# A change to a kernel

A Trainium2 kernel in Tile for eight cores. Each change is traced through the code before it is run; then its result is given, and at the end why.

## The inputs

From the reference program:

~~~python
kernel_name = 'mk_sandwich_d1_jaxref_r4_0dc602'
_drawn_inputs = setup_float32
def setup_float32(seed: int=0):
    np.random.seed(seed)
    _w = jnp.asarray
    def _L0_attn_setup():
        import jax, jax.numpy as jnp
        import numpy as np
        D_MODEL = 256
        NUM_HEADS = 16
        D_K = D_MODEL // NUM_HEADS
        B, S = (4, 512)
        key = jax.random.key(0)
        k1, k2, k3 = jax.random.split(key, 3)
        x = jax.random.normal(k1, (B, S, D_MODEL), dtype=jnp.float32)
        w_qkv = jax.random.normal(k2, (3, NUM_HEADS, D_K, D_MODEL), dtype=jnp.float32) / np.sqrt(D_MODEL)
        w_o = jax.random.normal(k3, (D_MODEL, D_MODEL), dtype=jnp.float32) / np.sqrt(D_MODEL)
        return {'x': x, 'w_qkv': w_qkv, 'w_o': w_o}
    _L0_attn_in = _L0_attn_setup()
    def _L0_ffn_setup():
        import jax, jax.numpy as jnp
        import numpy as np
        D_MODEL, D_FF, RANK = (256, 1024, 64)
        B, S = (4, 1024)
        key = jax.random.key(0)
        ks = jax.random.split(key, 7)
        return {'x': jax.random.normal(ks[0], (B, S, D_MODEL), dtype=jnp.float32), 'U1': jax.random.normal(ks[1], (D_MODEL, RANK), dtype=jnp.float32) * 0.02, 'V1': jax.random.normal(ks[2], (RANK, D_FF), dtype=jnp.float32) * 0.02, 'b1': jnp.zeros((D_FF,), dtype=jnp.float32), 'U2': jax.random.normal(ks[3], (D_FF, RANK), dtype=jnp.float32) * 0.02, 'V2': jax.random.normal(ks[4], (RANK, D_MODEL), dtype=jnp.float32) * 0.02, 'b2': jnp.zeros((D_MODEL,), dtype=jnp.float32)}
    _L0_ffn_in = _L0_ffn_setup()
    _d = {'L0_attn_x': _L0_attn_in['x'], 'L0_attn_w_qkv': _L0_attn_in['w_qkv'], 'L0_attn_w_o': _L0_attn_in['w_o'], 'L0_ffn_U1': _L0_ffn_in['U1'], 'L0_ffn_V1': _L0_ffn_in['V1'], 'L0_ffn_b1': _L0_ffn_in['b1'], 'L0_ffn_U2': _L0_ffn_in['U2'], 'L0_ffn_V2': _L0_ffn_in['V2'], 'L0_ffn_b2': _L0_ffn_in['b2']}
    _x0 = _d['L0_attn_x']
    _d['L0_attn_x'] = jax.random.normal(jax.random.fold_in(jax.random.key(0), 1), (8, 1024, 256), dtype=_x0.dtype)
    del _x0
    return _d
def setup_float32(seed=0):
    import zlib
    import numpy as np
    out = dict(_drawn_inputs(seed))
    spreads = {'L0_ffn_b1': (0.0, 0.1), 'L0_ffn_b2': (0.0, 0.1)}
    factors = {'L0_ffn_U1': 3.59, 'L0_ffn_V1': 3.605}
    for name, (base, spread) in spreads.items():
        noise = np.random.default_rng([zlib.crc32(name.encode()), seed]).standard_normal(out[name].shape)
        drawn = base * np.exp(spread * noise) if base else spread * noise
        out[name] = jnp.asarray(drawn.astype(out[name].dtype))
    for name, factor in factors.items():
        out[name] = (out[name] * factor).astype(out[name].dtype)
    return out
def setup_inputs():
    return {k: jnp.asarray(v).astype(jnp.bfloat16) for k, v in setup_float32(0).items()}
~~~

## The kernel

This version passes the check below.

~~~python
from concourse import mybir
import concourse.bass as bass
from concourse.masks import make_identity
FP = mybir.dt.float32
BF = mybir.dt.bfloat16
AF = mybir.ActivationFunctionType
ALU = mybir.AluOpType
EPS = 1e-5
NCH = 4
CW = 256
def input_shard_spec():
    return {"L0_attn_x": (("core_a", "core_b", "hbm"), None, None)}
def kernel(tc, ins, outs):
    nc = tc.nc
    out = outs[0]
    x_d = ins["L0_attn_x"][0].rearrange("(c t p) m -> c p t m", c=NCH, p=128)
    wqkv_d = ins["L0_attn_w_qkv"].rearrange("q h k m -> (q h k) m").rearrange("(r p) m -> p r m", p=128)
    with tc.sbuf_pool(name="const", bufs=1) as cp, \
         tc.sbuf_pool(name="work", bufs=2) as wp, \
         tc.sbuf_pool(name="ptp", bufs=8) as ptp, \
         tc.psum_pool(name="scp", bufs=3) as scp, \
         tc.psum_pool(name="avp", bufs=1) as avp, \
         tc.psum_pool(name="msp", bufs=1) as msp:
        msb = msp.tile([128, 2, 256], FP, name="msb")
        msn = [0]
        def ms(dt=FP):
            msn[0] += 1
            h = msb[:, msn[0] % 2, :]
            return h if dt == FP else h.bitcast(dt).rearrange("p (a b) -> p a b", a=2)
        xs = [cp.tile([128, 2, 256], BF, name=f"x{c}") for c in range(NCH)]
        wq_sb = cp.tile([128, 6, 256], BF, name="wq_sb")
        wo_sb = cp.tile([128, 2, 256], BF, name="wo_sb")
        u1 = cp.tile([128, 2, 64], BF, name="u1")
        v1 = cp.tile([65, 1024], BF, name="v1")
        u2 = cp.tile([128, 8, 64], BF, name="u2")
        v2 = cp.tile([65, 256], BF, name="v2")
        nc.sync.dma_start(out=xs[0][:], in_=x_d[0])
        nc.scalar.dma_start(out=wq_sb[:], in_=wqkv_d)
        for c in range(1, NCH):
            nc.sync.dma_start(out=xs[c][:], in_=x_d[c])
        nc.sync.dma_start(out=wo_sb[:], in_=ins["L0_attn_w_o"].rearrange("(r p) d -> p r d", p=128))
        nc.sync.dma_start(out=u1[:], in_=ins["L0_ffn_U1"].rearrange("(c p) r -> p c r", p=128))
        nc.sync.dma_start(out=v1[0:64, :], in_=ins["L0_ffn_V1"][:, :])
        nc.sync.dma_start(out=v1[64:65, :], in_=ins["L0_ffn_b1"][:].unsqueeze(0))
        nc.sync.dma_start(out=u2[:], in_=ins["L0_ffn_U2"].rearrange("(c p) r -> p c r", p=128))
        nc.sync.dma_start(out=v2[0:64, :], in_=ins["L0_ffn_V2"][:, :])
        nc.sync.dma_start(out=v2[64:65, :], in_=ins["L0_ffn_b2"][:].unsqueeze(0))
        warm = cp.tile([128, 512], BF, name="warm")
        nc.vector.memset(warm[:], 0.0)
        ident = cp.tile([128, 128], BF, name="ident")
        make_identity(nc, ident[:])
        nhalf = cp.tile([128, 2], FP, name="nhalf")
        nc.gpsimd.memset(nhalf[:], -0.5)
        par = cp.tile([128, 2], FP, name="par")
        wT = cp.tile([128, 3, 2, 256], BF, name="wT")
        woT = cp.tile([128, 2, 256], BF, name="woT")
        va = cp.tile([128, 8, 16, 17], BF, name="va")
        xT = [cp.tile([128, 2, CW], BF, name=f"xT{c}") for c in range(NCH)]
        qs = [cp.tile([128, 2, CW], BF, name=f"qs{c}") for c in range(NCH)]
        qp2 = [cp.tile([128, 2, 8, CW], BF, name=f"qp{c}") for c in range(2)]
        qp = [qp2[c % 2] for c in range(NCH)]
        kT = [cp.tile([128, 2, CW], BF, name=f"kT{c}") for c in range(NCH)]
        x1 = [cp.tile([128, 2, 256], FP, name=f"x1_{c}") for c in range(NCH)]
        nmr = [cp.tile([128, 2], FP, name=f"nmr{c}") for c in range(NCH)]
        res = [cp.tile([128, 2, 256], BF, name=f"res{c}") for c in range(NCH)]
        pT1 = [cp.tile([65, CW], BF, name=f"pT1_{c}") for c in range(NCH)]
        qf = [cp.tile([65, CW], BF, name=f"qf_{c}") for c in range(NCH)]
        every = [cp.tile([128, 8, 512], BF, name=f"ev{c}") for c in range(NCH)]
        nc.vector.memset(qp[0][:], 0.0)
        nc.gpsimd.memset(va[:, :, :, 16:17], 1.0)
        nc.gpsimd.memset(qp[1][:], 0.0)
        for c in range(NCH):
            nc.gpsimd.memset(pT1[c][64:65, :], 1.0)
            nc.gpsimd.memset(qf[c][64:65, :], 1.0)
        def stats(src, tag):
            st = wp.tile([128, 2, 6], FP, name="st" + tag)
            mv = wp.tile([128, 2, 2], FP, name="mv" + tag)
            ve = wp.tile([128, 2], FP, name="ve" + tag)
            rs = wp.tile([128, 2], FP, name="rs" + tag)
            for t in range(2):
                nc.vector.bn_stats(st[:, t, :], src[t])
            for t in range(2):
                nc.vector.bn_aggr(mv[:, t, :], st[:, t, :])
            nc.vector.tensor_scalar(ve[:], mv[:, :, 1], EPS, None, op0=ALU.add)
            nc.gpsimd.tensor_tensor(rs[:], ve[:], nhalf[:], op=ALU.pow)
            return mv, rs
        def ln_T(src, dst, tag):
            mv, rs = stats(src, tag)
            yield 2
            xn = wp.tile([128, 2, 256], BF, name="xn" + tag)
            for t in range(2):
                nc.vector.tensor_scalar(xn[:, t, :], src[t], mv[:, t, 0:1], rs[:, t:t + 1],
                                        op0=ALU.subtract, op1=ALU.mult)
            yield 1
            ps = ms(BF)
            for mc in range(2):
                for t in range(2):
                    nc.tensor.transpose(ps[:, mc, t * 128:(t + 1) * 128], xn[:, t, mc * 128:(mc + 1) * 128], ident[:])
            nc.vector.tensor_copy(dst[:], ps)
            yield 2
        def wtrans(i):
            ps = scp.tile([128, 2, 1024], BF, name="sc")
            for r in range(2):
                for mc in range(2):
                    nc.tensor.transpose(ps[:, 0, mc * 256 + r * 128:mc * 256 + r * 128 + 128],
                                        wq_sb[:, 2 * i + r, mc * 128:(mc + 1) * 128], ident[:])
            dst = wT[:, i, :, :].rearrange("p c d -> p (c d)")
            if i == 1:
                nc.scalar.copy(dst, ps[:, 0, 0:512])
            else:
                nc.vector.tensor_copy(dst, ps[:, 0, 0:512])
        def pad(c):
            for s in range(4):
                for b in range(2):
                    nc.vector.tensor_scalar(qp[c][32 * s:32 * s + 32, :, 2 * s + b, :], qs[c][32 * s:32 * s + 32, :, :],
                                            par[32 * s:32 * s + 32, b:b + 1], None, op0=ALU.mult)
                if s % 2 == 1:
                    yield 1
        def prep(c):
            yield from ln_T([xs[c][:, t, :] for t in range(2)], xT[c], "a")
            big = scp.tile([128, 4, CW], FP, name="sc") if c == 0 else None
            for qk, dst in ((0, qs[c]), (1, kT[c])):
                for T in range(2):
                    ps = big[:, qk * 2 + T, :] if c == 0 else ms()
                    for mc in range(2):
                        nc.tensor.matmul(ps, lhsT=wT[:, qk, mc, T * 128:(T + 1) * 128],
                                         rhs=xT[c][:, mc, :], start=(mc == 0), stop=(mc == 1))
                    if c == 0 and qk == 1:
                        nc.scalar.copy(dst[:, T, :], ps)
                    else:
                        nc.vector.tensor_copy(dst[:, T, :], ps)
                    yield 1
                if qk == 0:
                    yield from pad(c)
            for t in range(2):
                ps = ms()
                for mc in range(2):
                    nc.tensor.matmul(ps, lhsT=xT[c][:, mc, t * 128:(t + 1) * 128], rhs=wT[:, 2, mc, :],
                                     start=(mc == 0), stop=(mc == 1))
                nc.vector.tensor_copy(va[:, 2 * c + t, :, 0:16], ps.rearrange("p (h d) -> p h d", d=16))
                yield 1
        def wo_prep():
            for r in range(2):
                ps = ms(BF)[:, :, 0:128]
                for dc in range(2):
                    nc.tensor.transpose(ps[:, dc, :], wo_sb[:, r, dc * 128:(dc + 1) * 128], ident[:])
                nc.vector.tensor_copy(woT[:, :, r * 128:(r + 1) * 128], ps)
                yield 1
        units = []
        for c in range(NCH):
            for T in range(2):
                units.append((c, T, None, 2 * c + 1))
                for kb in [2 * c] + list(range(2 * c)):
                    for hf in range(2):
                        units.append((c, T, hf, kb))
        N = len(units)
        first_of = {}
        for n, (c, T, hf, kb) in enumerate(units):
            first_of.setdefault((c, T), n)
        last_of = {(c, T): n for n, (c, T, hf, kb) in enumerate(units)}
        st_sc, st_pt, st_av, st_at = {}, {}, {}, {}
        def S(n):
            c, T, hf, kb = units[n]
            sc = scp.tile([128, 1024], FP, name="sc")
            st_sc[n] = sc
            kk = kT[kb // 2][:, T, (kb % 2) * 128:(kb % 2) * 128 + 128]
            for b in range(2):
                rhs = qp[c][:, T, 4 * b:4 * b + 4, 128:] if hf is None else qp[c][:, T, 4 * hf + 2 * b:4 * hf + 2 * b + 2, :]
                nc.tensor.matmul(sc[:, b * 512:(b + 1) * 512], lhsT=kk, rhs=rhs, start=True, stop=True)
        def E(n):
            c, T, hf, kb = units[n]
            sc = st_sc.pop(n)
            pt = ptp.tile([128, 1024], BF, name="pt")
            st_pt[n] = pt
            nc.scalar.activation(pt[:], sc[:], AF.Exp, scale=0.25)
            if kb >= 2 * c:
                v = pt[:].rearrange("p (h q) -> p h q", h=8 if hf is None else 4)[:, :, 0:128]
                nc.gpsimd.affine_select(out=v, in_=v, pattern=[[0, 8 if hf is None else 4], [1, 128]],
                                        base=0, channel_multiplier=-1, compare_op=ALU.is_ge, fill=0.0)
        def A(n):
            c, T, hf, kb = units[n]
            pt = st_pt.pop(n)
            first = n == first_of[c, T]
            last = n == last_of[c, T]
            if first:
                st_av[c, T] = avp.tile([128, 2, 8, 17], FP, name="av")
            av = st_av[c, T]
            heads = range(8) if hf is None else range(4 * hf, 4 * hf + 4)
            for t in ([1] if hf is None else [0, 1]):
                for j, hh in enumerate(heads):
                    blk = pt[:, j * 128:(j + 1) * 128] if hf is None else pt[:, j * 256 + t * 128:j * 256 + t * 128 + 128]
                    nc.tensor.matmul(av[:, t, hh, :], lhsT=blk, rhs=va[:, kb, T * 8 + hh, :],
                                     start=(first and j == 0), stop=last, skip_group_check=True)
            if last:
                if T == 0:
                    st_at[c] = wp.tile([128, 2, 256], BF, name="at")
                rc = wp.tile([128, 2, 8], FP, name="rc")
                nc.vector.reciprocal(rc[:], av[:, :, :, 16])
                nc.vector.tensor_tensor(st_at[c][:, :, T * 128:(T + 1) * 128].rearrange("p t (h d) -> p t h d", d=16), av[:, :, :, 0:16],
                                        rc[:].unsqueeze(3).to_broadcast([128, 2, 8, 16]), op=ALU.mult)
                if T == 1:
                    add(post(c), 2)
        def post(c):
            at = st_at[c]
            aT = wp.tile([128, 2, CW], BF, name="aT")
            ps = ms(BF)
            for dc in range(2):
                for t in range(2):
                    nc.tensor.transpose(ps[:, dc, t * 128:(t + 1) * 128], at[:, t, dc * 128:(dc + 1) * 128], ident[:])
            nc.vector.tensor_copy(aT[:], ps)
            yield 2
            po = []
            for t in range(2):
                ps = ms()
                po.append(ps)
                for dc in range(2):
                    nc.tensor.matmul(ps, lhsT=aT[:, dc, t * 128:(t + 1) * 128], rhs=woT[:, dc, :],
                                     start=(dc == 0), stop=(dc == 1))
            mv, rs = stats(po, "b")
            yield ("hold", 2)
            for t in range(2):
                nc.vector.scalar_tensor_tensor(x1[c][:, t, :], po[t], rs[:, t:t + 1], xs[c][:, t, :], op0=ALU.mult, op1=ALU.add)
            nc.vector.scalar_tensor_tensor(nmr[c][:], mv[:, :, 0], -1.0, rs[:], op0=ALU.mult, op1=ALU.mult)
            yield 1
            hT = wp.tile([128, 2, CW], BF, name="hT")
            yield from ln_T([x1[c][:, t, :] for t in range(2)], hT, "c")
            pp = ms()[0:64, :]
            for mc in range(2):
                nc.tensor.matmul(pp, lhsT=u1[:, mc, :], rhs=hT[:, mc, :], start=(mc == 0), stop=(mc == 1))
            nc.vector.tensor_copy(pT1[c][0:64, :], pp)
            yield 1
        gst = {}
        def ffn_h(c, hf):
            if hf == 0:
                gst[c] = wp.tile([128, 8, CW], BF, name="gs")
            ph = scp.tile([128, 4, CW], FP, name="sc")
            for f in range(4):
                ff = hf * 4 + f
                nc.tensor.matmul(ph[:, f, :], lhsT=v1[:, ff * 128:(ff + 1) * 128], rhs=pT1[c][:], start=True, stop=True)
            nc.scalar.activation(gst[c][:, hf * 4:hf * 4 + 4, :], ph[:], AF.Gelu_apprx_tanh)
        def ffn_o(c):
            gs = gst[c]
            pq = ms()[0:64, :]
            for f in range(8):
                nc.tensor.matmul(pq, lhsT=u2[:, f, :], rhs=gs[:, f, :], start=(f == 0), stop=(f == 7))
            nc.vector.tensor_copy(qf[c][0:64, :], pq)
            yield 2
            pf = []
            for t in range(2):
                ps = ms()
                pf.append(ps)
                nc.tensor.matmul(ps, lhsT=qf[c][:, t * 128:(t + 1) * 128], rhs=v2[:], start=True, stop=True)
            mv, rs = stats(pf, "d")
            yield ("hold", 2)
            cst = wp.tile([128, 2], FP, name="cst")
            nc.vector.tensor_tensor(cst[:], mv[:, :, 0], rs[:], op=ALU.mult)
            nc.vector.tensor_tensor(cst[:], nmr[c][:], cst[:], op=ALU.subtract)
            ft = wp.tile([128, 2, 256], FP, name="ft")
            for t in range(2):
                nc.vector.scalar_tensor_tensor(ft[:, t, :], pf[t], rs[:, t:t + 1], x1[c][:, t, :], op0=ALU.mult, op1=ALU.add)
            for t in range(2):
                nc.vector.tensor_scalar(res[c][:, t, :], ft[:, t, :], cst[:, t:t + 1], None, op0=ALU.add)
            yield 1
        bg = []
        now = [0]
        held = []
        def add(gen, d=0, front=False):
            e = [now[0] + d, gen]
            bg.insert(0, e) if front else bg.append(e)
            return e
        def advance(e):
            try:
                r = next(e[1])
            except StopIteration:
                if e in bg:
                    bg.remove(e)
                return False
            if isinstance(r, tuple):
                held.append(e)
                r = r[1]
            e[0] = now[0] + r
            return True
        def step(force=False):
            if held:
                if force or held[0][0] <= now[0]:
                    advance(held.pop())
                return
            for e in list(bg):
                if force or e[0] <= now[0]:
                    if advance(e):
                        if e in bg:
                            bg.remove(e)
                            bg.append(e)
                        return
        def finish(e):
            while held:
                advance(held.pop())
            while advance(e):
                while held:
                    advance(held.pop())
        with tc.manual_schedule(engines={mybir.EngineType.PE, mybir.EngineType.Activation, mybir.EngineType.DVE}):
            nc.vector.tensor_reduce(par[:], ident[:].rearrange("p (s b d) -> p b s d", b=2, d=16), op=ALU.add, axis=mybir.AxisListType.XY)
            wps = scp.tile([128, 512], FP, name="sc")
            for _ in range(10):
                nc.tensor.matmul(wps[:], lhsT=warm[:, 0:128], rhs=warm[:], start=True, stop=True)
            p0 = [0, prep(0)]
            advance(p0)
            advance(p0)
            for i in range(3):
                wtrans(i)
            finish(p0)
            pe = {1: add(prep(1))}
            step()
            S(0)
            S(1)
            queue = []
            ready_av = 0
            for n in range(N):
                now[0] = n
                if n + 2 < N:
                    if units[n + 2][0] != units[n + 1][0]:
                        finish(pe[units[n + 2][0]])
                    S(n + 2)
                E(n)
                queue.append(n)
                k = 0
                while queue and queue[0] <= n - 2 and k < 2:
                    m = queue[0]
                    if m == first_of[units[m][0], units[m][1]] and n < ready_av:
                        break
                    A(queue.pop(0))
                    k += 1
                    if m == last_of[units[m][0], units[m][1]]:
                        ready_av = n + 2
                c = units[n][0]
                if n == first_of[c, 0] and c + 1 < NCH:
                    if c + 1 not in pe:
                        pe[c + 1] = add(prep(c + 1), 0, True)
                    if c == 0:
                        add(wo_prep(), 8)
                step()
                if c == 0:
                    step()
            while queue:
                A(queue.pop(0))
            tasks = [(cc_, hf) for cc_ in range(NCH - 1) for hf in range(2)]
            for k in range(len(tasks)):
                step(True)
                step(True)
                ffn_h(*tasks[k])
                if tasks[k][1] == 1:
                    add(ffn_o(tasks[k][0]))
            while bg:
                step(True)
            for hf in range(2):
                ffn_h(NCH - 1, hf)
            finish(add(ffn_o(NCH - 1)))
        with tc.collective(replica_groups=[list(range(8))], shared_outs=[e[:] for e in every], sems=4) as cc:
            for c in range(NCH):
                cc.remote_dma_broadcast_einops(every[c][:], res[c][:].rearrange("p t m -> p (t m)"), remote_sem=cc.sems[c], repeat="R p f -> S p R f")
            for c in range(NCH):
                cc.wait_inc(cc.sems[c], 16, acquire=[every[c][:]])
        od = out.rearrange("r (c t p) m -> c p r t m", c=NCH, p=128)
        for c in range(NCH):
            ev = every[c][:].rearrange("p r (t m) -> p r t m", t=2)
            for t in range(2):
                eng = nc.sync if t == 0 else nc.scalar
                eng.dma_start(out=od[c][:, :, t, :], in_=ev[:, :, t, :])
~~~

## The check

Each version is built for the chip and then run in the instruction-level simulator with its race detector on. The run must end, and the outputs must be finite and agree with the reference within bounds. A version can fail by a data race, a semaphore race, a deadlock, NaN or inf, wrong values, a read of memory that it has not written, or a refusal by the build. The simulator fills memory that was never written with NaN and refuses most reads of bytes that still belong to an earlier tile. Tile gives a tile its slot at its first write; tiles of one tag take their slots in the order in which the code first writes them, while other ready work may be reordered; a deadlock over slots is found when the kernel is built. The race detector takes semaphore waits and drains, with what follows from them, as order. Queue order serves between TensorE's matmuls and transposes, except in the row-tile case below; on another engine it does not order a compute instruction's write after an earlier compute instruction's read, whatever the distance. It also counts as data races, when nothing orders them, two engines on one PSUM bank and 32-partition quadrant, reads included; two matmuls from different row tiles of one tiling mode into one bank and quadrant; and two Pool instructions in which different Q7 cores both read or both write the same 16 partitions, the cores being counted from each operand's start partition. A wait on an engine's compute instruction covers its earlier compute instructions. Most reads of SBUF or PSUM bytes last written under another tensor's name are refused, padding included.

## Change 1, to the kernel above

~~~diff
--- before.py
+++ after.py
@@ -21,12 +21,9 @@
          tc.psum_pool(name="scp", bufs=3) as scp, \
          tc.psum_pool(name="avp", bufs=1) as avp, \
          tc.psum_pool(name="msp", bufs=1) as msp:
-        msb = msp.tile([128, 2, 256], FP, name="msb")
-        msn = [0]
         def ms(dt=FP):
-            msn[0] += 1
-            h = msb[:, msn[0] % 2, :]
-            return h if dt == FP else h.bitcast(dt).rearrange("p (a b) -> p a b", a=2)
+            t = msp.tile([128, 512], FP, name="ms")
+            return t[:] if dt == FP else t[:, 0:256].bitcast(dt)
         xs = [cp.tile([128, 2, 256], BF, name=f"x{c}") for c in range(NCH)]
         wq_sb = cp.tile([128, 6, 256], BF, name="wq_sb")
         wo_sb = cp.tile([128, 2, 256], BF, name="wo_sb")
@@ -46,11 +43,8 @@
         nc.sync.dma_start(out=v2[0:64, :], in_=ins["L0_ffn_V2"][:, :])
         nc.sync.dma_start(out=v2[64:65, :], in_=ins["L0_ffn_b2"][:].unsqueeze(0))
         warm = cp.tile([128, 512], BF, name="warm")
-        nc.vector.memset(warm[:], 0.0)
         ident = cp.tile([128, 128], BF, name="ident")
-        make_identity(nc, ident[:])
         nhalf = cp.tile([128, 2], FP, name="nhalf")
-        nc.gpsimd.memset(nhalf[:], -0.5)
         par = cp.tile([128, 2], FP, name="par")
         wT = cp.tile([128, 3, 2, 256], BF, name="wT")
         woT = cp.tile([128, 2, 256], BF, name="woT")
@@ -61,43 +55,42 @@
         qp = [qp2[c % 2] for c in range(NCH)]
         kT = [cp.tile([128, 2, CW], BF, name=f"kT{c}") for c in range(NCH)]
         x1 = [cp.tile([128, 2, 256], FP, name=f"x1_{c}") for c in range(NCH)]
-        nmr = [cp.tile([128, 2], FP, name=f"nmr{c}") for c in range(NCH)]
-        res = [cp.tile([128, 2, 256], BF, name=f"res{c}") for c in range(NCH)]
-        pT1 = [cp.tile([65, CW], BF, name=f"pT1_{c}") for c in range(NCH)]
-        qf = [cp.tile([65, CW], BF, name=f"qf_{c}") for c in range(NCH)]
-        every = [cp.tile([128, 8, 512], BF, name=f"ev{c}") for c in range(NCH)]
-        nc.vector.memset(qp[0][:], 0.0)
-        nc.gpsimd.memset(va[:, :, :, 16:17], 1.0)
-        nc.gpsimd.memset(qp[1][:], 0.0)
-        for c in range(NCH):
-            nc.gpsimd.memset(pT1[c][64:65, :], 1.0)
-            nc.gpsimd.memset(qf[c][64:65, :], 1.0)
+        nmr = [cp.tile([128, 2], FP, name=f"nmr{c}") for c in range(5)]
+        res = [cp.tile([128, 2, 256], BF, name=f"res{c}") for c in range(5)]
+        pT1 = [cp.tile([65, CW], BF, name=f"pT1_{c}") for c in range(5)]
+        qf = [cp.tile([65, CW], BF, name=f"qf_{c}") for c in range(5)]
+        every = [cp.tile([128, 8, 512 if c < 3 else 256], BF, name=f"ev{c}") for c in range(5)]
         def stats(src, tag):
+            k = len(src)
             st = wp.tile([128, 2, 6], FP, name="st" + tag)
             mv = wp.tile([128, 2, 2], FP, name="mv" + tag)
             ve = wp.tile([128, 2], FP, name="ve" + tag)
             rs = wp.tile([128, 2], FP, name="rs" + tag)
-            for t in range(2):
+            for t in range(k):
                 nc.vector.bn_stats(st[:, t, :], src[t])
-            for t in range(2):
+            for t in range(k):
                 nc.vector.bn_aggr(mv[:, t, :], st[:, t, :])
-            nc.vector.tensor_scalar(ve[:], mv[:, :, 1], EPS, None, op0=ALU.add)
-            nc.gpsimd.tensor_tensor(rs[:], ve[:], nhalf[:], op=ALU.pow)
+            nc.vector.tensor_scalar(ve[:, 0:k], mv[:, 0:k, 1], EPS, None, op0=ALU.add)
+            nc.gpsimd.tensor_tensor(rs[:, 0:k], ve[:, 0:k], nhalf[:, 0:k], op=ALU.pow)
             return mv, rs
         def ln_T(src, dst, tag):
+            k = len(src)
             mv, rs = stats(src, tag)
             yield 2
             xn = wp.tile([128, 2, 256], BF, name="xn" + tag)
-            for t in range(2):
+            for t in range(k):
                 nc.vector.tensor_scalar(xn[:, t, :], src[t], mv[:, t, 0:1], rs[:, t:t + 1],
                                         op0=ALU.subtract, op1=ALU.mult)
             yield 1
-            ps = ms(BF)
+            to_T([xn[:, t, :] for t in range(k)], dst)
+            yield 2
+        def to_T(src, dst):
+            k = len(src)
+            ps = ms(BF)[:, 0:256 * k].rearrange("p (a q) -> p a q", a=2)
             for mc in range(2):
-                for t in range(2):
-                    nc.tensor.transpose(ps[:, mc, t * 128:(t + 1) * 128], xn[:, t, mc * 128:(mc + 1) * 128], ident[:])
-            nc.vector.tensor_copy(dst[:], ps)
-            yield 2
+                for t in range(k):
+                    nc.tensor.transpose(ps[:, mc, t * 128:(t + 1) * 128], src[t][:, mc * 128:(mc + 1) * 128], ident[:])
+            nc.vector.tensor_copy(dst, ps)
         def wtrans(i):
             ps = scp.tile([128, 2, 1024], BF, name="sc")
             for r in range(2):
@@ -105,161 +98,163 @@
                     nc.tensor.transpose(ps[:, 0, mc * 256 + r * 128:mc * 256 + r * 128 + 128],
                                         wq_sb[:, 2 * i + r, mc * 128:(mc + 1) * 128], ident[:])
             dst = wT[:, i, :, :].rearrange("p c d -> p (c d)")
-            if i == 1:
-                nc.scalar.copy(dst, ps[:, 0, 0:512])
-            else:
-                nc.vector.tensor_copy(dst, ps[:, 0, 0:512])
-        def pad(c):
-            for s in range(4):
-                for b in range(2):
-                    nc.vector.tensor_scalar(qp[c][32 * s:32 * s + 32, :, 2 * s + b, :], qs[c][32 * s:32 * s + 32, :, :],
-                                            par[32 * s:32 * s + 32, b:b + 1], None, op0=ALU.mult)
-                if s % 2 == 1:
-                    yield 1
+            (nc.vector.tensor_copy if i == 2 else nc.scalar.copy)(dst, ps[:, 0, 0:512])
+        def pad_op(eng, c, s_, b, T):
+            eng.tensor_scalar(qp[c][32 * s_:32 * s_ + 32, T, 2 * s_ + b, :], qs[c][32 * s_:32 * s_ + 32, T, :],
+                              par[32 * s_:32 * s_ + 32, b:b + 1], None, op0=ALU.mult)
         def prep(c):
             yield from ln_T([xs[c][:, t, :] for t in range(2)], xT[c], "a")
-            big = scp.tile([128, 4, CW], FP, name="sc") if c == 0 else None
+            big = scp.tile([128, 2, 2, CW], FP, name="sc")
             for qk, dst in ((0, qs[c]), (1, kT[c])):
                 for T in range(2):
-                    ps = big[:, qk * 2 + T, :] if c == 0 else ms()
                     for mc in range(2):
-                        nc.tensor.matmul(ps, lhsT=wT[:, qk, mc, T * 128:(T + 1) * 128],
+                        nc.tensor.matmul(big[:, qk, T, :], lhsT=wT[:, qk, mc, T * 128:(T + 1) * 128],
                                          rhs=xT[c][:, mc, :], start=(mc == 0), stop=(mc == 1))
-                    if c == 0 and qk == 1:
-                        nc.scalar.copy(dst[:, T, :], ps)
+                if c == 0 and qk == 1:
+                    for T in range(2):
+                        nc.scalar.copy(dst[:, T, :], big[:, qk, T, :])
+                elif c == 0:
+                    nc.vector.tensor_copy(dst[:, 0, :], big[:, qk, 0, :])
+                    nc.scalar.copy(dst[:, 1, :], big[:, qk, 1, :])
+                else:
+                    nc.vector.tensor_copy(dst[:], big[:, qk, :, :])
+                yield 1
+                if qk == 0:
+                    if c == 0:
+                        for s_ in range(4):
+                            for b in range(2):
+                                pad_op(nc.vector, c, s_, b, 0)
+                                pad_op(nc.gpsimd, c, s_, b, 1)
                     else:
-                        nc.vector.tensor_copy(dst[:, T, :], ps)
+                        for s_ in range(4):
+                            for b in range(2):
+                                pad_op(nc.vector if s_ < 2 else nc.gpsimd, c, s_, b, slice(0, 2))
                     yield 1
-                if qk == 0:
-                    yield from pad(c)
+            ps = ms().rearrange("p (t d) -> p t d", t=2)
             for t in range(2):
-                ps = ms()
                 for mc in range(2):
-                    nc.tensor.matmul(ps, lhsT=xT[c][:, mc, t * 128:(t + 1) * 128], rhs=wT[:, 2, mc, :],
+                    nc.tensor.matmul(ps[:, t, :], lhsT=xT[c][:, mc, t * 128:(t + 1) * 128], rhs=wT[:, 2, mc, :],
                                      start=(mc == 0), stop=(mc == 1))
-                nc.vector.tensor_copy(va[:, 2 * c + t, :, 0:16], ps.rearrange("p (h d) -> p h d", d=16))
-                yield 1
+            nc.vector.tensor_copy(va[:, 2 * c:2 * c + 2, :, 0:16], ps.rearrange("p t (h d) -> p t h d", d=16))
+            yield 2
         def wo_prep():
+            ps = ms(BF).rearrange("p (a b) -> p a b", a=2)
             for r in range(2):
-                ps = ms(BF)[:, :, 0:128]
                 for dc in range(2):
-                    nc.tensor.transpose(ps[:, dc, :], wo_sb[:, r, dc * 128:(dc + 1) * 128], ident[:])
-                nc.vector.tensor_copy(woT[:, :, r * 128:(r + 1) * 128], ps)
-                yield 1
+                    nc.tensor.transpose(ps[:, dc, r * 128:(r + 1) * 128], wo_sb[:, r, dc * 128:(dc + 1) * 128], ident[:])
+            nc.vector.tensor_copy(woT[:], ps)
+            yield 2
         units = []
-        for c in range(NCH):
-            for T in range(2):
-                units.append((c, T, None, 2 * c + 1))
-                for kb in [2 * c] + list(range(2 * c)):
-                    for hf in range(2):
-                        units.append((c, T, hf, kb))
+        for i in range(8):
+            units += [(i, 0, i), (i, 1, i)] + [(i, T, kb) for T in range(2) for kb in range(i)]
         N = len(units)
-        first_of = {}
-        for n, (c, T, hf, kb) in enumerate(units):
-            first_of.setdefault((c, T), n)
-        last_of = {(c, T): n for n, (c, T, hf, kb) in enumerate(units)}
+        first_of, last_of = {}, {}
+        for n, u in enumerate(units):
+            first_of.setdefault(u[0], n)
+            last_of[u[0]] = n
+        pieces = [(0, 1), (2, 3), (4, 5), (6,), (7,)]
+        piece_of = {i: k for k, p in enumerate(pieces) for i in p}
         st_sc, st_pt, st_av, st_at = {}, {}, {}, {}
         def S(n):
-            c, T, hf, kb = units[n]
-            sc = scp.tile([128, 1024], FP, name="sc")
+            i, T, kb = units[n]
+            sc = scp.tile([128, 8, 128], FP, name="sc")
             st_sc[n] = sc
             kk = kT[kb // 2][:, T, (kb % 2) * 128:(kb % 2) * 128 + 128]
             for b in range(2):
-                rhs = qp[c][:, T, 4 * b:4 * b + 4, 128:] if hf is None else qp[c][:, T, 4 * hf + 2 * b:4 * hf + 2 * b + 2, :]
-                nc.tensor.matmul(sc[:, b * 512:(b + 1) * 512], lhsT=kk, rhs=rhs, start=True, stop=True)
+                nc.tensor.matmul(sc[:, 4 * b:4 * b + 4, :], lhsT=kk, rhs=qp[i // 2][:, T, 4 * b:4 * b + 4, (i % 2) * 128:(i % 2) * 128 + 128],
+                                 start=True, stop=True)
         def E(n):
-            c, T, hf, kb = units[n]
+            i, T, kb = units[n]
             sc = st_sc.pop(n)
-            pt = ptp.tile([128, 1024], BF, name="pt")
+            pt = ptp.tile([128, 8, 128], BF, name="pt")
             st_pt[n] = pt
             nc.scalar.activation(pt[:], sc[:], AF.Exp, scale=0.25)
-            if kb >= 2 * c:
-                v = pt[:].rearrange("p (h q) -> p h q", h=8 if hf is None else 4)[:, :, 0:128]
-                nc.gpsimd.affine_select(out=v, in_=v, pattern=[[0, 8 if hf is None else 4], [1, 128]],
+            if kb == i:
+                nc.gpsimd.affine_select(out=pt[:], in_=pt[:], pattern=[[0, 8], [1, 128]],
                                         base=0, channel_multiplier=-1, compare_op=ALU.is_ge, fill=0.0)
         def A(n):
-            c, T, hf, kb = units[n]
+            i, T, kb = units[n]
             pt = st_pt.pop(n)
-            first = n == first_of[c, T]
-            last = n == last_of[c, T]
+            first, last = n == first_of[i], n == last_of[i]
             if first:
-                st_av[c, T] = avp.tile([128, 2, 8, 17], FP, name="av")
-            av = st_av[c, T]
-            heads = range(8) if hf is None else range(4 * hf, 4 * hf + 4)
-            for t in ([1] if hf is None else [0, 1]):
-                for j, hh in enumerate(heads):
-                    blk = pt[:, j * 128:(j + 1) * 128] if hf is None else pt[:, j * 256 + t * 128:j * 256 + t * 128 + 128]
-                    nc.tensor.matmul(av[:, t, hh, :], lhsT=blk, rhs=va[:, kb, T * 8 + hh, :],
-                                     start=(first and j == 0), stop=last, skip_group_check=True)
+                st_av[i] = avp.tile([128, 16, 17], FP, name="av")
+            av = st_av[i]
+            for hh in range(8):
+                nc.tensor.matmul(av[:, T * 8 + hh, :], lhsT=pt[:, hh, :], rhs=va[:, kb, T * 8 + hh, :],
+                                 start=(first and hh == 0), stop=last, skip_group_check=True)
             if last:
-                if T == 0:
-                    st_at[c] = wp.tile([128, 2, 256], BF, name="at")
-                rc = wp.tile([128, 2, 8], FP, name="rc")
-                nc.vector.reciprocal(rc[:], av[:, :, :, 16])
-                nc.vector.tensor_tensor(st_at[c][:, :, T * 128:(T + 1) * 128].rearrange("p t (h d) -> p t h d", d=16), av[:, :, :, 0:16],
-                                        rc[:].unsqueeze(3).to_broadcast([128, 2, 8, 16]), op=ALU.mult)
-                if T == 1:
-                    add(post(c), 2)
-        def post(c):
-            at = st_at[c]
+                p = piece_of[i]
+                t = pieces[p].index(i)
+                if t == 0:
+                    st_at[p] = wp.tile([128, 2, 256], BF, name="at")
+                rc = wp.tile([128, 16], FP, name="rc")
+                nc.vector.reciprocal(rc[:], av[:, :, 16])
+                nc.vector.tensor_tensor(st_at[p][:, t, :].rearrange("p (h d) -> p h d", d=16), av[:, :, 0:16],
+                                        rc[:].unsqueeze(2).to_broadcast([128, 16, 16]), op=ALU.mult)
+                if t == len(pieces[p]) - 1:
+                    add(post(p), 2)
+        def tok(tile_list, p):
+            return [tile_list[i // 2][:, i % 2, :] for i in pieces[p]]
+        def post(p):
+            k = len(pieces[p])
+            W = 128 * k
+            at = st_at[p]
             aT = wp.tile([128, 2, CW], BF, name="aT")
-            ps = ms(BF)
-            for dc in range(2):
-                for t in range(2):
-                    nc.tensor.transpose(ps[:, dc, t * 128:(t + 1) * 128], at[:, t, dc * 128:(dc + 1) * 128], ident[:])
-            nc.vector.tensor_copy(aT[:], ps)
-            yield 2
-            po = []
-            for t in range(2):
-                ps = ms()
-                po.append(ps)
+            to_T([at[:, t, :] for t in range(k)], aT[:, :, 0:W])
+            yield 2
+            ps = ms().rearrange("p (t m) -> p t m", t=2)
+            for t in range(k):
                 for dc in range(2):
-                    nc.tensor.matmul(ps, lhsT=aT[:, dc, t * 128:(t + 1) * 128], rhs=woT[:, dc, :],
+                    nc.tensor.matmul(ps[:, t, :], lhsT=aT[:, dc, t * 128:(t + 1) * 128], rhs=woT[:, dc, :],
                                      start=(dc == 0), stop=(dc == 1))
-            mv, rs = stats(po, "b")
+            mv, rs = stats([ps[:, t, :] for t in range(k)], "b")
             yield ("hold", 2)
-            for t in range(2):
-                nc.vector.scalar_tensor_tensor(x1[c][:, t, :], po[t], rs[:, t:t + 1], xs[c][:, t, :], op0=ALU.mult, op1=ALU.add)
-            nc.vector.scalar_tensor_tensor(nmr[c][:], mv[:, :, 0], -1.0, rs[:], op0=ALU.mult, op1=ALU.mult)
+            xr, x1r = tok(xs, p), tok(x1, p)
+            for t in range(k):
+                nc.vector.scalar_tensor_tensor(x1r[t], ps[:, t, :], rs[:, t:t + 1], xr[t], op0=ALU.mult, op1=ALU.add)
+            nc.vector.scalar_tensor_tensor(nmr[p][:, 0:k], mv[:, 0:k, 0], -1.0, rs[:, 0:k], op0=ALU.mult, op1=ALU.mult)
             yield 1
             hT = wp.tile([128, 2, CW], BF, name="hT")
-            yield from ln_T([x1[c][:, t, :] for t in range(2)], hT, "c")
-            pp = ms()[0:64, :]
+            yield from ln_T(x1r, hT[:, :, 0:W], "c")
+            pp = ms()[0:64, 0:W]
             for mc in range(2):
-                nc.tensor.matmul(pp, lhsT=u1[:, mc, :], rhs=hT[:, mc, :], start=(mc == 0), stop=(mc == 1))
-            nc.vector.tensor_copy(pT1[c][0:64, :], pp)
+                nc.tensor.matmul(pp, lhsT=u1[:, mc, :], rhs=hT[:, mc, 0:W], start=(mc == 0), stop=(mc == 1))
+            nc.vector.tensor_copy(pT1[p][0:64, 0:W], pp)
             yield 1
         gst = {}
-        def ffn_h(c, hf):
-            if hf == 0:
-                gst[c] = wp.tile([128, 8, CW], BF, name="gs")
-            ph = scp.tile([128, 4, CW], FP, name="sc")
-            for f in range(4):
-                ff = hf * 4 + f
-                nc.tensor.matmul(ph[:, f, :], lhsT=v1[:, ff * 128:(ff + 1) * 128], rhs=pT1[c][:], start=True, stop=True)
-            nc.scalar.activation(gst[c][:, hf * 4:hf * 4 + 4, :], ph[:], AF.Gelu_apprx_tanh)
-        def ffn_o(c):
-            gs = gst[c]
-            pq = ms()[0:64, :]
+        def ffn_h(p):
+            k = len(pieces[p])
+            W = 128 * k
+            gst[p] = wp.tile([128, 8, CW], BF, name="gs")
+            for hf in range(k):
+                ph = scp.tile([128, 8 // k, W], FP, name="sc")
+                for f in range(8 // k):
+                    ff = hf * (8 // k) + f
+                    nc.tensor.matmul(ph[:, f, :], lhsT=v1[:, ff * 128:(ff + 1) * 128], rhs=pT1[p][:, 0:W], start=True, stop=True)
+                nc.scalar.activation(gst[p][:, hf * (8 // k):(hf + 1) * (8 // k), 0:W], ph[:], AF.Gelu_apprx_tanh)
+        def ffn_o(p):
+            k = len(pieces[p])
+            W = 128 * k
+            gs = gst[p]
+            pq = ms()[0:64, 0:W]
             for f in range(8):
-                nc.tensor.matmul(pq, lhsT=u2[:, f, :], rhs=gs[:, f, :], start=(f == 0), stop=(f == 7))
-            nc.vector.tensor_copy(qf[c][0:64, :], pq)
-            yield 2
-            pf = []
-            for t in range(2):
-                ps = ms()
-                pf.append(ps)
-                nc.tensor.matmul(ps, lhsT=qf[c][:, t * 128:(t + 1) * 128], rhs=v2[:], start=True, stop=True)
-            mv, rs = stats(pf, "d")
+                nc.tensor.matmul(pq, lhsT=u2[:, f, :], rhs=gs[:, f, 0:W], start=(f == 0), stop=(f == 7))
+            nc.vector.tensor_copy(qf[p][0:64, 0:W], pq)
+            yield 2
+            ps = ms().rearrange("p (t m) -> p t m", t=2)
+            for t in range(k):
+                nc.tensor.matmul(ps[:, t, :], lhsT=qf[p][:, t * 128:(t + 1) * 128], rhs=v2[:], start=True, stop=True)
+            mv, rs = stats([ps[:, t, :] for t in range(k)], "d")
             yield ("hold", 2)
             cst = wp.tile([128, 2], FP, name="cst")
-            nc.vector.tensor_tensor(cst[:], mv[:, :, 0], rs[:], op=ALU.mult)
-            nc.vector.tensor_tensor(cst[:], nmr[c][:], cst[:], op=ALU.subtract)
+            nc.vector.tensor_tensor(cst[:, 0:k], mv[:, 0:k, 0], rs[:, 0:k], op=ALU.mult)
+            nc.vector.tensor_tensor(cst[:, 0:k], nmr[p][:, 0:k], cst[:, 0:k], op=ALU.subtract)
             ft = wp.tile([128, 2, 256], FP, name="ft")
-            for t in range(2):
-                nc.vector.scalar_tensor_tensor(ft[:, t, :], pf[t], rs[:, t:t + 1], x1[c][:, t, :], op0=ALU.mult, op1=ALU.add)
-            for t in range(2):
-                nc.vector.tensor_scalar(res[c][:, t, :], ft[:, t, :], cst[:, t:t + 1], None, op0=ALU.add)
+            x1r = tok(x1, p)
+            for t in range(k):
+                nc.vector.scalar_tensor_tensor(ft[:, t, :], ps[:, t, :], rs[:, t:t + 1], x1r[t], op0=ALU.mult, op1=ALU.add)
+            for t in range(k):
+                nc.vector.tensor_scalar(res[p][:, t, :], ft[:, t, :], cst[:, t:t + 1], None, op0=ALU.add)
             yield 1
         bg = []
         now = [0]
@@ -298,71 +293,90 @@
             while advance(e):
                 while held:
                     advance(held.pop())
-        with tc.manual_schedule(engines={mybir.EngineType.PE, mybir.EngineType.Activation, mybir.EngineType.DVE}):
+        with tc.manual_schedule(engines={mybir.EngineType.PE, mybir.EngineType.Activation, mybir.EngineType.DVE, mybir.EngineType.Pool}):
+            nc.vector.memset(warm[:], 0.0)
+            make_identity(nc, ident[:])
+            nc.gpsimd.memset(nhalf[:], -0.5)
+            nc.vector.memset(qp[0][:, 0, :, :], 0.0)
+            nc.gpsimd.memset(qp[0][:, 1, :, :], 0.0)
+            wps = avp.tile([128, 512], FP, name="av")
+            def heat(k):
+                for _ in range(k):
+                    nc.tensor.matmul(wps[:], lhsT=warm[:, 0:128], rhs=warm[:], start=True, stop=True)
+            heat(10)
             nc.vector.tensor_reduce(par[:], ident[:].rearrange("p (s b d) -> p b s d", b=2, d=16), op=ALU.add, axis=mybir.AxisListType.XY)
-            wps = scp.tile([128, 512], FP, name="sc")
-            for _ in range(10):
-                nc.tensor.matmul(wps[:], lhsT=warm[:, 0:128], rhs=warm[:], start=True, stop=True)
             p0 = [0, prep(0)]
             advance(p0)
-            advance(p0)
-            for i in range(3):
+            for i in range(2):
                 wtrans(i)
-            finish(p0)
+            heat(2)
+            advance(p0)
+            advance(p0)
+            heat(3)
+            advance(p0)
+            advance(p0)
+            advance(p0)
             pe = {1: add(prep(1))}
             step()
             S(0)
+            nc.gpsimd.memset(qp[1][:, 0, :, :], 0.0)
             S(1)
+            wtrans(2)
+            advance(p0)
+            nc.gpsimd.memset(va[:, :, :, 16:17], 1.0)
+            nc.gpsimd.memset(qp[1][:, 1, :, :], 0.0)
+            step()
+            for c in range(5):
+                nc.vector.memset(pT1[c][64:65, :], 1.0)
+                nc.vector.memset(qf[c][64:65, :], 1.0)
             queue = []
             ready_av = 0
             for n in range(N):
                 now[0] = n
                 if n + 2 < N:
-                    if units[n + 2][0] != units[n + 1][0]:
-                        finish(pe[units[n + 2][0]])
+                    i2 = units[n + 2][0]
+                    if n + 2 == first_of[i2] and i2 % 2 == 0:
+                        finish(pe[i2 // 2])
                     S(n + 2)
                 E(n)
-                queue.append(n)
+                i = units[n][0]
+                queue.append((n, n + (3 if units[n][2] == i else 2)))
                 k = 0
-                while queue and queue[0] <= n - 2 and k < 2:
-                    m = queue[0]
-                    if m == first_of[units[m][0], units[m][1]] and n < ready_av:
+                while queue and queue[0][1] <= n and k < 2:
+                    m = queue[0][0]
+                    if m == first_of[units[m][0]] and n < ready_av:
                         break
-                    A(queue.pop(0))
+                    A(m)
+                    queue.pop(0)
                     k += 1
-                    if m == last_of[units[m][0], units[m][1]]:
+                    if m == last_of[units[m][0]]:
                         ready_av = n + 2
-                c = units[n][0]
-                if n == first_of[c, 0] and c + 1 < NCH:
-                    if c + 1 not in pe:
-                        pe[c + 1] = add(prep(c + 1), 0, True)
-                    if c == 0:
-                        add(wo_prep(), 8)
+                if n == first_of[i] and i in (2, 4):
+                    pe[i // 2 + 1] = add(prep(i // 2 + 1), 0, True)
+                if n == 6:
+                    add(wo_prep(), 6)
                 step()
-                if c == 0:
+                if n < 6:
                     step()
             while queue:
-                A(queue.pop(0))
-            tasks = [(cc_, hf) for cc_ in range(NCH - 1) for hf in range(2)]
-            for k in range(len(tasks)):
+                A(queue.pop(0)[0])
+            for p in range(4):
                 step(True)
                 step(True)
-                ffn_h(*tasks[k])
-                if tasks[k][1] == 1:
-                    add(ffn_o(tasks[k][0]))
+                ffn_h(p)
+                add(ffn_o(p))
             while bg:
                 step(True)
-            for hf in range(2):
-                ffn_h(NCH - 1, hf)
-            finish(add(ffn_o(NCH - 1)))
-        with tc.collective(replica_groups=[list(range(8))], shared_outs=[e[:] for e in every], sems=4) as cc:
-            for c in range(NCH):
-                cc.remote_dma_broadcast_einops(every[c][:], res[c][:].rearrange("p t m -> p (t m)"), remote_sem=cc.sems[c], repeat="R p f -> S p R f")
-            for c in range(NCH):
+            ffn_h(4)
+            finish(add(ffn_o(4)))
+        with tc.collective(replica_groups=[list(range(8))], shared_outs=[e[:] for e in every], sems=5) as cc:
+            for c in range(5):
+                W = 256 * len(pieces[c])
+                cc.remote_dma_broadcast_einops(every[c][:], res[c][:].rearrange("p t m -> p (t m)")[:, 0:W], remote_sem=cc.sems[c], repeat="R p f -> S p R f")
+            for c in range(5):
                 cc.wait_inc(cc.sems[c], 16, acquire=[every[c][:]])
-        od = out.rearrange("r (c t p) m -> c p r t m", c=NCH, p=128)
-        for c in range(NCH):
-            ev = every[c][:].rearrange("p r (t m) -> p r t m", t=2)
-            for t in range(2):
+        od = out.rearrange("r (i p) m -> i p r m", p=128)
+        for c in range(5):
+            for t, i in enumerate(pieces[c]):
                 eng = nc.sync if t == 0 else nc.scalar
-                eng.dma_start(out=od[c][:, :, t, :], in_=ev[:, :, t, :])
+                eng.dma_start(out=od[i], in_=every[c][:, :, t * 256:(t + 1) * 256])
~~~

### Trace

1. The hunks in order.
 - `msb` (one tile with two alternating halves) becomes a tile per call, tag "ms", one 2 KiB bank, bufs=1.
 - The memsets and `make_identity` move into the scheduled block, which now orders Pool too.
 - `nmr`, `res`, `pT1`, `qf` and `every` become five pieces. `stats`, `ln_T` and `to_T` take k blocks.
 - Pads are split between DVE and Pool. `prep` always uses a "sc" tile `big`.
 - `wo_prep` becomes one segment.
 - Units become 128-row query blocks i, and `av` becomes [128,16,17].
 - `post`, `ffn_h` and `ffn_o` go by piece.
 - The driver has new lags. `wo_prep` is added at n == 6 with delay 6.
 - The collective has five semaphores.

2. PSUM space: scp is 3 × 2 banks, avp is 1 (`wps` at 2048 B is the largest; `av` is 16·17·4 = 1088 B), and msp is 1. That makes 8 of 8, so it fits. `S` writes 4·128 = 512 columns per matmul, which is one bank.

3. Can the single "ms" slot deadlock? Each `ms()` tile is written and read within one generator segment, except across `yield ("hold", 2)`. There `step` serves only `held`, and `finish` drains it first with `while held`. No second `ms()` comes between, and this closes.

4. "sc" slots at the start: wtrans(0), wtrans(1), big, S(0), S(1), wtrans(2), S(2). Each reuse waits on copies issued earlier, or, for S(2), at most on E(0). E(0) needs only S(0), so there is no cycle.

5. Do Pool pads race with Pool memsets? A pad at partition 64 runs on cores 0 and 1 as counted from its start, while the 128-partition memset used cores 4 and 5 there.
 - For c = 0, the memset of `qp[0][:, 1, :, :]` precedes the `pow` on Pool. DVE's `xn` waits on that `pow`, and PE, then the `qs` copies, then the pads follow from it. Ordered.
 - For c = 1, prep(1)'s `pow` precedes the `qp[1]` memsets, so it does not cover them. However, prep(1) is finished at n = 4 (n + 2 = 6 = first_of[2]). PE issued A(0) at n = 3, which waits on E(0)'s `affine_select`, a Pool instruction after both memsets. The big matmuls follow A(0), then the `qs` copy on DVE, then the pads. Ordered through PE.

6. prep(0)'s direct advances: stats; xn; to_T; after `heat(3)`, qk=0, pads, qk=1; after `wtrans(2)`, V. S(0) comes after qk=1, so `kT[0]` and `qp[0]` are written. The V step follows `wtrans(2)`, which writes `wT[:, 2]`. Sound.

7. Who writes `woT` before `post(0)` reads it? The only writer is `wo_prep`, which runs from `bg` when its due time is reached. The passing code added it at n = 0, due 8. Here it is `if n == 6: add(wo_prep(), 6)`, due 12. The reader is the second segment of `post(0)`, so its time has to be counted. Unit starts are 0, 2, 6, 12, 20, 30, 42, 56.

8. The A calls by hand. Queue entries (unit, ready): (0,3), (1,4), (2,5), (3,6), (4,6), (5,7), (6,9).
 - n = 3: A(0).
 - n = 4: A(1), last of i = 0, so `ready_av` = 6. This is t = 0 of piece 0, so no post yet.
 - n = 5: unit 2 is a first unit and 5 < 6, so the loop breaks.
 - n = 6: A(2), A(3).
 - n = 7: A(4), A(5). Unit 5 is last of i = 1, t = 1 = len − 1, so `add(post(p), 2)` gives due 9.

9. The `bg` list. prep(1) was removed by `finish` at n = 4. From n = 6 there is one `step()` per n, because `if n < 6` ends.
 - n = 6: prep(2) is added in front (due 6) and wo_prep behind it (due 12). The step runs prep(2) stats, due 8. List: [wo 12, prep2 8].
 - n = 7: post added. List: [wo 12, prep2 8, post 9]. Nothing is due.
 - n = 8: prep2 runs `xn`, due 9, and moves to the end: [wo 12, post 9, prep2 9].
 - n = 9: wo is not due; post runs its first segment (`to_T` into `aT`), `yield 2`, due 11: [wo 12, prep2 9, post 11].
 - n = 10: prep2 runs `to_T`, due 12: [wo 12, post 11, prep2 12]. n + 2 = 12 is first_of[3], but 3 is odd, so no `finish`.
 - n = 11: wo is due 12 and not run; post, due 11, runs its second segment.

10. That segment issues `nc.tensor.matmul(ps[:, t, :], lhsT=aT[...], rhs=woT[:, dc, :], ...)`. `wo_prep` has not run a line, so `nc.vector.tensor_copy(woT[:], ps)` does not exist yet in the code order. Could a dependency make the matmul wait for it? Dependencies come from earlier accesses, and here no earlier write of `woT` exists; the later copy becomes a write after this read. Could any other line fill `woT`? It has no memset or DMA; only `wo_sb` is loaded. The matmul therefore reads a `woT` that was never written.

11. Remaining places.
 - The memset of `va` ones precedes A(0).
 - `pT1[c][64:65]` is set before the loop for all five pieces.
 - Pieces with k = 1 read only `[:, 0:k]` and `[..., 0:W]`, so unwritten second halves stay unread.
 - `every[3]` and `every[4]` are 8 × 256, matching W = 256, and the outputs cover blocks 0 to 7 once.
 - `pt` backlog stays near four of 8 slots.

12. Ranking: the `woT` read is fixed by Python scheduling, so it is certain on every run. No race or slot cycle was found to precede it. If the read were let through, NaN would follow, but the first fault met is the read itself. The forecast is a read of `woT` before anything has written it, at n = 11, one trip before `wo_prep` is due.

Verdict before the run: it reads memory that it has not written, or goes out of bounds (chance of passing: 4 in 100).

### Result

The version read memory that it had not written, or went out of bounds.

~~~text
concourse.bass_interp.WorkerFailure: Worker process crashed during simulation: 1 (exit code 1), 2 (exit code 1), 3 (exit code 1), 4 (exit code 1), 5 (exit code 1), 6 (exit code 1), 7 (exit code 1), 8 (exit code 1)
Worker 1 raised RuntimeError: Attempt to read data for sbuf tensor woT_139 (id: 21) accessed memory that's uninitialized
(The other workers' errors are in this exception's `raised`, and on stderr.)
~~~

## Trying a fix

Steps 7 to 10 already found this: the message's `woT_139` (id 21) is `woT`, read at n = 11 by `post(0)`, while `add(wo_prep(), 6)` is due at 12. A repair can place `wo_prep` earlier; n = 7 is a trip whose `step()` otherwise runs nothing.

~~~diff
--- before.py
+++ after.py
@@ -355,5 +355,5 @@
                     pe[i // 2 + 1] = add(prep(i // 2 + 1), 0, True)
                 if n == 6:
-                    add(wo_prep(), 6)
+                    add(wo_prep(), 1)
                 step()
                 if n < 6:
~~~

With delay 1 `wo_prep` heads `bg` and runs at n = 7; `prep(2)` and `post(0)` keep trips 8 to 11, so `woT` is written four trips before its read. Its "ms" tile closes in one segment. In the tail `post(3)` ends by n = 69, and `ffn_o(0)` and `ffn_o(1)` read "gs" before its two slots come round. What remains is a race or wrong values that the first stop hid, in the Pool pads or the collective. Chance of passing: 86 in 100.

The patched version passed the check.

The run confirms that with delay 1 the write of `woT` is in the code before `post(0)` reads it, and that no further fault shows in the check; the patched version was not run on a chip. The patch cures the fault. It adds the read's wait for the copy, and the first "ms" tile of `post(0)`, written at n = 9, now follows that of `wo_prep` in the one slot and waits for its copy. It gives up no part of the change. The order still rests on counted trips; keeping the entry of `wo_prep` and calling `finish` on it before that segment would also serve.

## Why change 1 failed

Tile orders a read after the writes that stand before it in the code; a later copy can be ordered only after the read. The refusal of the read is the check's rule, and the order comes from the code.

In the first kernel `add(wo_prep(), 8)` ran at n = 0, and both halves of `woT` were emitted, at n = 8 and n = 11, before the reading segment at n = 13.

On a chip. Not run: it would multiply by whatever bytes lay there, since the transposed weights are not yet written.

The trace in hindsight. Steps 7 to 10 decided it, and they hold when recounted: the unit starts 0, 2, 6 and 12, the A calls at n = 3 to 7 and the `bg` order from n = 6 to 11. The patched version passes with one delay changed, so the doubts on the single "ms" slot, the "sc" slots and the Pool pads in steps 3 to 5 are settled for the simulator and the build.

To carry over. When a change moves the trip at which a once-only setup generator in a queue of delayed generators falls due, or the trip of its first reader, recount the trip at which it runs against the trip of its first reader, because Tile cannot order a read after a write that the code emits later.
